# A change to a kernel

A Trainium2 kernel in raw Bass. Each change is traced through the code before it is run; then its result is given, and at the end why.

## The inputs

From the reference program:

~~~python
kernel_name = 'mk_vit_tower_d1_tok_img768_r4_e442e7'
~~~

The reference program's inputs, by name, type and shape:

~~~text
x: float32 [64, 3, 224, 224]
L0_tok_W: float32 [192, 768]
L0_tok_b: float32 [192]
L0_attn_qkv_w: float32 [576, 192]
L0_attn_qkv_b: float32 [576]
L0_attn_ln_g: float32 [192]
L0_attn_ln_b: float32 [192]
L0_ffn_W1: float32 [8, 768, 192]
L0_ffn_b1: float32 [8, 768]
L0_ffn_W2: float32 [8, 192, 768]
L0_ffn_b2: float32 [8, 192]
L0_ffn_Wr1: float32 [192, 192]
L0_ffn_br1: float32 [192]
L0_ffn_Wr2: float32 [8, 192]
L0_ffn_br2: float32 [8]
~~~

## The kernel

This version passes the check below. Parts that the changes do not touch are left out, as marked.

~~~python
from contextlib import ExitStack
import concourse.bass as bass
from concourse import mybir
F32 = mybir.dt.float32
F16 = mybir.dt.float16
BF16 = mybir.dt.bfloat16
U32 = mybir.dt.uint32
I32 = mybir.dt.int32
U16 = mybir.dt.uint16
ALU = mybir.AluOpType
ACT = mybir.ActivationFunctionType
AX = mybir.AxisListType
P = 128
IMAGES = 64
TOKENS = 196
DIM = 192
# ... lines 17 to 46 left out
EXPERTS = 8
HIDDEN = 768
FCH = HIDDEN // P
GT = 256
GTILES = GT // P
ROWS_ALL = IMAGES * TOKENS
FGROUPS = ROWS_ALL // GT
T = 512
TJ = T // P
NT = (2 * ROWS_ALL + EXPERTS * (T - 1)) // T
FULL = (2 * ROWS_ALL - EXPERTS * (T - 1) + T - 1) // T
CAP = ROWS_ALL
XROW = 2 * DIM
# ... lines 60 to 67 left out
LAG = 2
DEEP = 3
MID = 4
MID_PS = 3
RING = 8
SELECT = EXPERTS
# ... lines 74 to 79 stand in the diff
        eng.wait_ge(sem, value)
class Step:
    def __init__(self, body, kk, ahead):
# ... lines 83 to 91 left out
        self.before = body + (k // STEPS) // 2
# ... lines 93 to 98 left out
        self.before = body + k // 2
class Router:
    def __init__(self, nc, ctx):
        def sb(name, shape, dt=F32):
            return ctx.enter_context(nc.sbuf_tensor(name, shape, dt))
# ... lines 104 to 108 left out
        self.first_slot = sb("first_slot", [P, EXPERTS])
        self.carry = sb("carry", [P, EXPERTS])
        self.ones = sb("ones", [P, P], BF16)
        self.before = sb("before", [P, P], BF16)
# ... lines 113 to 126 left out
def attention_phase(nc, x_t, w_tok, w_qk_a, w_qk_b, w_v_a, w_v_b, b_tok, b_qk, b_v, ln_cols, row_consts, ident_in,
# ... lines 128 to 130 left out
    with ctx:
        def sb(name, shape, dt=F32):
            return ctx.enter_context(nc.sbuf_tensor(name, shape, dt))
        def ps(name, shape, dt=F32):
            return ctx.enter_context(nc.psum_tensor(name, shape, dt))
        def sem(name):
            return ctx.enter_context(nc.semaphore(name))
# ... lines 138 to 322 left out
        def _(sp):
# ... lines 324 to 361 left out
            def load_part(body, which):
                wait(sp, part_ready, 3 * body)
                def part(dram, r0, r1):
# ... lines 365 to 403 left out
            def step(body, kk):
                k = kk % STEPS
                if kk == -FILL:
                    sp.dma_start(wtok[:], w_tok).then_inc(wtok_in, 16)
                    load_x(Pair(0, 0, 0))
                    for dst, src in LOADS:
                        sp.dma_start(dst, src).then_inc(weights_in, 16)
                    load_x(Pair(0, 0, 1))
                    store_h(Pair(0, 0, 0))
                    load_x(Pair(0, 0, 2))
                    for low in range(2):
                        store_parts(Pair(0, 0, 0), low)
                    for g in range(GROUPS):
                        for low in range(2):
                            stack(Pair(0, 0, 0), low, g)
                    store_h(Pair(0, 0, 1))
                elif kk < 0:
                    return
                elif k == 0:
                    load_x(Pair(body, kk, 3))
                    load_h(Pair(body, kk, -1))
                elif k == 1:
                    if kk == 1 and not (isinstance(body, int) and body == 0):
                        store_part(body - 1)
                    elif kk == BODY_STEPS + 1:
                        store_part(body)
                    store_parts(Pair(body, kk, 1), 0)
                elif k == 2:
                    store_parts(Pair(body, kk, 1), 1)
                    for g in range(2):
                        for low in range(2):
                            stack(Pair(body, kk, 1), low, g)
                elif k == 3:
                    for low in range(2):
                        stack(Pair(body, kk, 1), low, 2)
                    store_y(Pair(body, kk, -1))
                elif k == 4:
                    store_h(Pair(body, kk, 2))
                elif k == 5:
                    store_rows(Pair(body, kk, -2))
                if kk == 3 and isinstance(body, int) and body == 0:
                    blank_memory()
                if kk == 10 and isinstance(body, int) and body == 1:
                    store_biases()
                if kk in (2, 4):
                    load_part(body, kk // 2 - 1)
# ... lines 450 to 460 left out
        def _(pe):
            pe.wait_ge(wtok_split, 2)
            def project_patches(pr, half, c, chunks=range(PCH)):
                if pr.there:
# ... lines 465 to 473 left out
                    for f in chunks:
                        nc.tensor.matmul(out, x_hi[:, f, tokens], wtok_h[:, f, :], start=(f == 0), stop=False)
                        nc.tensor.matmul(out, x_hi[:, f, tokens], wtok_l[:, f, :], start=False, stop=False)
                        ins = nc.tensor.matmul(out, x_lo[:, f, tokens], wtok_h[:, f, :], start=False,
# ... lines 478 to 488 left out
            def transpose_xn(pr, n):
                if pr.there:
# ... lines 491 to 493 left out
                    for c in range(TILES):
                        last = nc.tensor.transpose(bank[:, c * HALF:(c + 1) * HALF], xn[:, c, n, :],
# ... lines 496 to 510 left out
            def project_v(pr, im, tiles):
# ... lines 512 to 518 left out
                if pr.there:
                    for c in tiles:
# ... lines 521 to 527 left out
                        last = nc.tensor.matmul(out, x_b[:, tokens], wv_bl[:], start=False, stop=True)
                    if c == 1:
                        last.then_inc(p_ready[im], 1)
            def transpose_back(st):
                if st.there:
# ... lines 533 to 535 left out
                    for u in range(2):
                        last = nc.tensor.transpose(m_bank[0:HALF, u * P:(u + 1) * P],
# ... lines 538 to 542 left out
            def scores(st, heads):
                if st.there:
# ... lines 545 to 547 left out
                    for hh in heads:
                        head = HG * st.group + hh
                        wait(pe, max_ready, HG * st.s + hh - 1)
                        for u in range(2):
                            last = nc.tensor.matmul(s_bank[hh % 2][0:HALF, u, 0:TOKENS],
# ... lines 553 to 634 left out
            def step(body, kk):
                if kk == -FILL:
                    fill_pipeline()
                scores(Step(body, kk, LOOK), (0, 1))
                mix(Step(body, kk, -1))
                transpose_back(Step(body, kk, -2))
                scores_less_max(Step(body, kk, 0), (0, 1))
                scores(Step(body, kk, LOOK), (2, 3))
                if kk >= 0:
                    between_heads(body, kk)
                scores_less_max(Step(body, kk, 0), (2, 3))
                transpose_max(Step(body, kk, 1))
                if kk >= 0:
                    after_heads(body, kk)
# ... lines 649 to 857 left out
            def step(body, kk):
                k = kk % STEPS
                if kk == -FILL:
                    fill_pipeline()
                row_maxima(Step(body, kk, LOOK), (0, 1))
                normalise(Step(body, kk, -2))
                low_maxima(Step(body, kk, 1))
                if kk >= 0:
                    if k == 1:
                        take_low_plain(Pair(body, kk, 1))
                    elif k == 2:
                        take_h(Pair(body, kk, 2), 0)
                        statistics(Pair(body, kk, 2), 0)
                    elif k == 4:
                        take_v(Pair(body, kk, 1), 0)
                        take_v(Pair(body, kk, 1), 1)
                    elif k == 5:
                        split_low(Pair(body, kk, 2))
                row_maxima(Step(body, kk, LOOK), (2, 3))
                if kk >= 0:
                    if k == 0:
                        add_tilde(Pair(body, kk, 1))
                    elif k == 1:
                        take_low_tilde(Pair(body, kk, 1))
                    elif k == 2:
                        take_h(Pair(body, kk, 2), 1)
                        statistics(Pair(body, kk, 2), 1)
                    elif k == 3:
                        statistics_n(Pair(body, kk, -1))
                    elif k == 4:
                        take_xt_a(Pair(body, kk, 2))
                    if kk == 11:
                        low_part(body)
                    if kk == 4 and isinstance(body, int) and body == 1:
                        split_biases()
                    if kk == 10 and isinstance(body, int) and body == 0:
                        prepare_router()
# ... lines 895 to 1015 left out
            def step(body, kk):
                k = kk % STEPS
                if kk == -FILL:
                    fill_pipeline()
                copy_mixed(Step(body, kk, -1))
                high_maxima(Step(body, kk, 1))
                exponentials(Step(body, kk, 0), (0, 1))
                if k >= 3:
                    high_patches(Pair(body, kk, 3), k - 2)
                elif k == 0:
                    layernorm_n(Pair(body, kk, -2), (0, 1))
                elif k == 1:
                    take_high_tilde(Pair(body, kk, 1))
                exponentials(Step(body, kk, 0), (2, 3))
                copy_max_rows(Step(body, kk, 1))
                if k == 2:
                    high_patches(Pair(body, kk, 3), 0)
                if kk >= 0:
                    if k == 0:
                        take_high_plain(Pair(body, kk, 1))
                    elif k == 1:
                        layernorm_n(Pair(body, kk, -2), (2, 3))
                    elif k == 3:
                        high_rows(Pair(body, kk, -2))
                    elif k == 4:
                        take_xt_b(Pair(body, kk, 2))
                        split_high(Pair(body, kk, 2))
                    elif k == 5:
                        for i in range(BLOCKS):
                            take_qk(Pair(body, kk, 2), i)
                    if kk in (8, 9):
                        high_part(body, kk - 8)
            run_bodies(act, step)
        @block.gpsimd
        def _(pool):
# ... lines 1051 to 1061 left out
            def layernorm(pr):
                if pr.there:
# ... lines 1064 to 1069 left out
                    for n, f0, c0, nf in ((0, 0, 0, P), (1, P, 0, HI), (1, P, HI, HI)):
                        ins = nc.gpsimd.tensor_tensor(xn[:, :, n, c0:c0 + nf], centred[:, :, f0:f0 + nf],
# ... lines 1072 to 1112 left out
            def step(body, kk):
                k = kk % STEPS
                if kk == -FILL:
                    first, second = Pair(0, 0, 0), Pair(0, 0, 1)
                    split_patches(first, (0, 1, 2, 3))
                    split_patches(second, (0, 1))
                    pool.wait_ge(consts_set, CONSTS)
                    inverse_deviation(first)
                    layernorm(first)
                    split_patches(second, (2, 3))
                    add_beside(first)
                    inverse_deviation(second)
                    layernorm(second)
                    pool.wait_ge(setup_n, 4)
                    nc.gpsimd.affine_select(router.before[:], router.ones[:], [[1, P]], ALU.is_gt, 0.0, base=0,
                                            channel_multiplier=-1).then_inc(before_set, 1)
                if k == 0:
                    add_beside(Pair(body, kk, 1))
                    if Pair(body, kk, 1).there:
                        pool.wait_ge(tilde_ready, Pair(body, kk, 1).u + 1)
                    split_patches(Pair(body, kk, 2), (3,))
                elif k == 1:
                    if Pair(body, kk, 1).there:
                        pool.wait_ge(plain_lo_ready, Pair(body, kk, 1).u + 1)
                    sum_rows(Pair(body, kk, -1))
                elif k == 3:
                    if kk >= 0:
                        inverse_deviation(Pair(body, kk, 2))
                        layernorm(Pair(body, kk, 2))
                elif k == 4:
                    split_patches(Pair(body, kk, 3), (0,))
                    if kk >= 0:
                        inverse_deviation_n(Pair(body, kk, -1))
                        low_rows(Pair(body, kk, -2))
                elif k == 5:
                    if kk >= 0 and Pair(body, kk, 2).there:
                        pool.wait_ge(x_split, 4 * (Pair(body, kk, 2).u + 1))
                    split_patches(Pair(body, kk, 3), (1, 2))
# ... lines 1151 to 1157 stand in the diff
            return ctx.enter_context(nc.sbuf_tensor(name, shape, dt))
        def ps(name, shape, dt=F32):
            return ctx.enter_context(nc.psum_tensor(name, shape, dt))
        def sem(name):
            return ctx.enter_context(nc.semaphore(name))
        three = sb("three", [P, P], BF16)
        ids, first_slot, carry = router.ids, router.first_slot, router.carry
# ... lines 1165 to 1176 left out
        chosen = [sb(f"chosen{i}", [P, GTILES, EXPERTS], BF16) for i in range(2)]
        place = sb("place", [P, GTILES, EXPERTS])
# ... lines 1179 to 1189 left out
        expert_i = sb("expert_i", [P, NT], I32)
        base_i = sb("base_i", [P, NT], I32)
        counts = sb("counts", [P, EXPERTS])
        done = sb("done", [P, EXPERTS])
        tiles_i = sb("tiles_i", [P, EXPERTS], I32)
        tiles_s = sb("tiles_s", [P, EXPERTS], I32)
# ... lines 1196 to 1202 stand in the diff
        past_done = sb("past_done", [P, REST, EXPERTS])
        rest_f = sb("rest_f", [P, REST])
        start_f = sb("start_f", [P, REST])
        local = sb("local", [P, REST])
        is_expert = sb("is_expert", [P, REST, EXPERTS])
        count_f = sb("count_f", [P, REST])
# ... lines 1209 to 1212 left out
        low_row = sb("low_row", [P, REST])
        high_row = sb("high_row", [P, REST])
        above = sb("above", [P, REST, TJ])
        below = sb("below", [P, REST, TJ])
        valid = sb("valid", [P, REST, TJ])
        keep = sb("keep", [P, REST, TJ], I32)
        unused = sb("unused", [P, REST, TJ])
        instead = sb("instead", [P, REST, TJ], I32)
        wst = [sb(f"wst{i}", [P, 2, PACK], BF16) for i in range(DEEP)]
        xT = [sb(f"xT{i}", [P, 3, T], F16) for i in range(DEEP)]
# ... lines 1223 to 1228 stand in the diff
        mh = [sb(f"mh{i}", [P, T], BF16) for i in range(MID)]
        ml = [sb(f"ml{i}", [P, T], BF16) for i in range(MID)]
        y_out = [sb(f"y_out{i}", [P, TJ, DIM]) for i in range(2)]
        mid_bank = [ps(f"mid_bank{i}", [P, 512]) for i in range(MID_PS)]
        y_bank = [ps(f"y_bank{i}", [P, 2, 256]) for i in range(2)]
        x_bank = ps("x_bank", [P, 512]).bitcast(F16)[:, 0:3 * GT].rearrange("p (b n) -> p b n", b=3)
# ... lines 1235 to 1240 stand in the diff
        rows_set = sem("rows_set")
        rows_in = [sem(f"rows_in{i}") for i in range(RING)]
        token_ready = sem("token_ready")
# ... lines 1244 to 1252 left out
        placed = sem("placed")
        sent = [sem(f"sent{i}") for i in range(RING)]
        selected = sem("selected")
        plan = sem("plan")
# ... lines 1257 to 1260 left out
        gate_step = sem("gate_step")
        mid_ready = sem("mid_ready")
        mh_ready = sem("mh_ready")
        ml_ready = sem("ml_ready")
# ... lines 1265 to 1281 stand in the diff
            return 0 <= i < NT
        block = ctx.enter_context(nc.Block())
        @block.sync
        def _(sp):
            def load_rows(g):
                if group_there(g):
                    q = g % RING
                    wait(sp, sent[q], SENT * (g // RING))
                    sp.dma_start(row[q][:, :, 0:XROW], split_rows[g:g + 1].rearrange("o (p j) e -> p (o j) e", p=P)
                                 ).then_inc(rows_in[q], 16)
            def load_tile(i):
                q = i % DEEP
# ... lines 1294 to 1300 stand in the diff
                wait(sp, xe_ready, i - DEEP + 1)
                sp.dma_start(wst[q][:], packed.rearrange("(e t) p n -> e t p n", t=2)[bass.ds(e, 1)]
                             .rearrange("o t p n -> p (o t) n")).then_inc(w_in[q], 16)
                if i == 0:
                    for g in range(SELECT - 1):
                        sp.wait_ge(sent[g], SENT)
                last = i + SELECT - 1
                if last < FGROUPS:
                    sp.wait_ge(sent[last % RING], SENT * (last // RING + 1))
                sp.dma_start_transpose(xT[q][:].bitcast(U16), slots[bass.ds(at, T), 0:XROW]).then_inc(xT_in[q], 16)
                wait(sp, gate_step, gate_steps(i - DEEP + 1))
                wait(sp, added, 16 * TJ * (i - DEEP + 1))
# ... lines 1313 to 1317 left out
            for it in range(ITERATIONS):
                load_rows(it + AHEAD)
# ... lines 1320 to 1328 stand in the diff
                if group_there(g):
                    pe.wait_ge(rows_in[g % RING], 16 * (g // RING + 1))
                    wait(pe, xt_ready, g)
                    for b in range(3):
                        for j in range(GTILES):
                            last = nc.tensor.transpose(x_bank[:, b, j * P:(j + 1) * P],
                                                       row[g % RING][:, j, b * P:(b + 1) * P], router.ident16[:])
                    last.then_inc(xt_ps_ready, 1)
            def router_hidden(g):
                if group_there(g):
                    pe.wait_ge(xt_ready, g + 1)
                    wait(pe, rh_ready, 2 * g)
                    for n in range(2):
                        for b, x in enumerate((0, 1, 2, 0, 1)):
                            last = nc.tensor.matmul(r_bank[:, n, :], router.wr1[:, b, n * P:(n + 1) * P],
                                                    xt[g % 2][:, x, :], start=(b == 0), stop=(b == 4))
                    last.then_inc(r1_ready, 1)
            def router_scores(g):
                if group_there(g):
                    pe.wait_ge(rh_ready, 2 * (g + 1))
                    wait(pe, routed, ROUTE * (g - 1) + 1)
                    wait(pe, placed, PLACE * (g - 1) + 2)
                    for j in range(GTILES):
# ... lines 1352 to 1354 left out
                        last = nc.tensor.matmul(score_ps[:, j, :], rh[g % 2][:, 1, cols], router.wr2[1][:], start=False,
                                                stop=True)
                    last.then_inc(score_ps_ready, 1)
            def count(g):
                if group_there(g):
                    q = g % 2
                    pe.wait_ge(routed, ROUTE * (g + 1))
                    wait(pe, placed, PLACE * (g - 1) + 2)
                    nc.tensor.matmul(place_ps[:, 0, :], router.before[:], chosen[q][:, 0, :], start=True, stop=True)
                    nc.tensor.matmul(place_ps[:, 1, :], router.before[:], chosen[q][:, 1, :], start=True, stop=False)
                    nc.tensor.matmul(place_ps[:, 1, :], router.ones[:], chosen[q][:, 0, :], start=False, stop=True)
# ... lines 1366 to 1371 stand in the diff
                if c == 0:
                    pe.wait_ge(w_in[q], 16 * (i // DEEP + 1))
# ... lines 1374 to 1386 left out
            def project(n):
# ... lines 1388 to 1390 left out
                if c == 0:
                    wait(pe, evicted, TJ * i)
# ... lines 1393 to 1395 left out
                for j in range(TJ):
# ... lines 1397 to 1401 left out
                    last = nc.tensor.matmul(o, ml[n % MID][:, cols], high, start=False, stop=False,
                                            skip_group_check=True)
                if c == FCH - 1:
                    for j in range(TJ):
                        last = nc.tensor.matmul(y_bank[j // 2][:, j % 2, 0:DIM], three[:],
                                                wst[q][:, :, PACK - BIAS_COLS:], start=False, stop=True,
                                                skip_group_check=True)
                last.then_inc(used, 1)
            pe.wait_ge(consts_set, CONSTS)
            for it in range(ITERATIONS + 1):
                for c in range(FCH):
# ... lines 1413 to 1415 left out
                    if c == 0:
                        transpose_rows(it)
                    elif c == 1:
                        count(it - 1)
                    elif c == 2:
# ... lines 1421 to 1426 stand in the diff
        def _(dve):
            for s in range(RING):
# ... lines 1429 to 1437 left out
            def route(g):
                if group_there(g):
                    q = g % 2
                    dve.wait_ge(score_ps_ready, g + 1)
                    nc.vector.tensor_tensor(score[:], score_ps, router.br2[:], ALU.add).then_inc(routed, 1)
# ... lines 1443 to 1447 left out
                    nc.vector.tensor_tensor(gap[q][:], top[:, :, 1], top[:, :, 0], ALU.subtract).then_inc(routed, 1)
# ... lines 1449 to 1456 left out
                    shape = [P, GTILES, 2, EXPERTS]
# ... lines 1458 to 1463 left out
            def gates(g):
                if group_there(g):
# ... lines 1466 to 1472 left out
                    words = row[g % RING][:, :, XROW + 4:XROW + 8].bitcast(F32)
                    nc.vector.tensor_tensor(words[:, :, 1], expd[q][:], share[:], ALU.mult).then_inc(gates_ready, 1)
# ... lines 1475 to 1477 left out
            def find_place(g):
                if group_there(g):
                    q = g % 2
                    dve.wait_ge(place_ps_ready, g + 1)
                    nc.vector.tensor_tensor(place[:], place_ps[:, 0:GTILES, :],
                                            carry[:].unsqueeze(1).to_broadcast([P, GTILES, EXPERTS]), ALU.add
                                            ).then_inc(placed, 1)
                    dve.wait_ge(placed, PLACE * g + 1)
                    nc.vector.tensor_tensor(carry[:], place_ps[:, 2, :], carry[:], ALU.add).then_inc(placed, 1)
                    shape = [P, GTILES, 2, EXPERTS]
                    nc.vector.tensor_tensor(picked[:], onehot[q][:], place[:].unsqueeze(2).to_broadcast(shape), ALU.mult
                                            ).then_inc(placed, 1)
                    dve.wait_ge(placed, PLACE * g + 3)
                    nc.vector.reduce_sum(spot_f[:].unsqueeze(3), picked[:], AX.X).then_inc(placed, 1)
# ... lines 1492 to 1497 stand in the diff
                    dve.wait_ge(placed, PLACE * (i + SELECT - 1) + 2)
                    wait(dve, selected, base)
                    nc.vector.tensor_tensor(waiting[:], carry[:], taken[:], ALU.subtract).then_inc(selected, 1)
                    dve.wait_ge(selected, base + 1)
                    nc.vector.max(longest[:], waiting[:]).then_inc(selected, 1)
                    dve.wait_ge(selected, base + 2)
                    nc.vector.max_index(longest_at[:], longest[:], waiting[:]).then_inc(selected, 1)
                    dve.wait_ge(selected, base + 3)
                    nc.vector.tensor_copy(expert_f[:, i:i + 1], longest_at[:, 0:1]).then_inc(selected, 1)
                    nc.vector.tensor_copy(expert_i[:, i:i + 1], longest_at[:, 0:1]).then_inc(selected, 1)
                    dve.wait_ge(selected, base + 4)
                    nc.vector.tensor_scalar(is_longest[:], ids[:], expert_f[:, i:i + 1], None, ALU.is_equal
                                            ).then_inc(selected, 1)
                    dve.wait_ge(selected, base + 6)
                    nc.vector.tensor_tensor(starts[:], is_longest[:], taken[:], ALU.mult).then_inc(selected, 1)
                    nc.vector.scalar_tensor_tensor(taken[:], is_longest[:], float(T), taken[:], ALU.mult, ALU.add
                                                   ).then_inc(selected, 1)
                    dve.wait_ge(selected, base + 7)
                    nc.vector.reduce_sum(start[:], starts[:], AX.X).then_inc(selected, 1)
                    dve.wait_ge(selected, base + 9)
                    nc.vector.tensor_copy(base_i[:, i:i + 1], start[:]).then_inc(selected, 1)
            def plan_rest(part):
                def step(ins):
# ... lines 1521 to 1527 stand in the diff
                    step(nc.vector.tensor_tensor(done[:], taken[:], first_slot[:], ALU.subtract))
                    step(nc.vector.tensor_tensor(waiting[:], carry[:], taken[:], ALU.subtract))
                    dve.wait_ge(plan, 3)
                    step(nc.vector.tensor_scalar(tiles_i[:], waiting[:], float(T - 1), None, ALU.add))
                    dve.wait_ge(plan, 4)
                    step(nc.vector.tensor_scalar(tiles_s[:], tiles_i[:], 9, None, ALU.arith_shift_right))
                    dve.wait_ge(plan, 5)
                    step(nc.vector.tensor_copy(scan[0][:, 4:], tiles_s[:]))
                    dve.wait_ge(plan, 6)
                    for s, by in enumerate((1, 2, 4)):
                        step(nc.vector.tensor_tensor(scan[s + 1][:, 4:], scan[s][:, 4:],
                                                     scan[s][:, 4 - by:4 + EXPERTS - by], ALU.add))
                        dve.wait_ge(plan, 7 + s)
                elif part == 1:
                    numbers = tile_no[:].unsqueeze(2).to_broadcast(shape)
                    step(nc.vector.tensor_tensor(past[:], numbers, scan[3][:, 4:].unsqueeze(1).to_broadcast(shape),
                                                 ALU.is_ge))
                    dve.wait_ge(plan, 10)
# ... lines 1546 to 1548 left out
                    dve.wait_ge(plan, 12)
# ... lines 1550 to 1553 left out
                elif part == 2:
# ... lines 1555 to 1560 left out
                    dve.wait_ge(plan, 18)
                    step(nc.vector.reduce_sum(count_f[:].unsqueeze(2), past_count[:], AX.X))
                    step(nc.vector.reduce_sum(done_f[:].unsqueeze(2), past_done[:], AX.X))
                    dve.wait_ge(plan, 20)
                elif part == 3:
                    step(nc.vector.scalar_tensor_tensor(wanted[:], local[:], float(T), done_f[:], ALU.mult, ALU.add))
                    step(nc.vector.tensor_scalar(latest[:], count_f[:], float(T), 0.0, ALU.subtract, ALU.max))
                    dve.wait_ge(plan, 22)
                    step(nc.vector.tensor_tensor(offset[:], wanted[:], latest[:], ALU.min))
                    dve.wait_ge(plan, 23)
                    step(nc.vector.scalar_tensor_tensor(base_i[:, FULL:], expert_f[:, FULL:], float(CAP), offset[:],
                                                        ALU.mult, ALU.add))
                    step(nc.vector.tensor_copy(expert_i[:, FULL:], expert_f[:, FULL:]))
                    dve.wait_ge(plan, 25)
                elif part == 4:
                    shape = [P, REST, TJ]
                    step(nc.vector.tensor_tensor(low_row[:], wanted[:], offset[:], ALU.subtract))
# ... lines 1578 to 1596 stand in the diff
                nc.vector.scalar_tensor_tensor(ml[n % MID][:], mid_bank[n % MID_PS][:], 0.0, mh[n % MID][:],
                                               ALU.max, ALU.subtract).then_inc(ml_ready, 1)
            def tile_gates(i):
                q = i % 2
                words = tail[i % DEEP][:].rearrange("p j c -> p (j c)").bitcast(F32).rearrange("p (j c) -> p j c", j=TJ)
                token = tail[i % DEEP][:].rearrange("p j c -> p (j c)").bitcast(I32).rearrange("p (j c) -> p j c", j=TJ)
                base = gate_steps(i)
                dve.wait_ge(tail_in[i % DEEP], 16 * (i // DEEP + 1))
                if i == FULL:
                    dve.wait_ge(plan, PLAN)
                nc.vector.scalar_tensor_tensor(gate_m[:], words[:, :, 1], expert_f[:, i:i + 1], words[:, :, 2],
                                               ALU.is_equal, ALU.mult).then_inc(gate_step, 1)
                if i >= FULL:
                    nc.vector.tensor_tensor(kept[:], token[:, :, 0], keep[:, i - FULL, :], ALU.bitwise_and
                                            ).then_inc(gate_step, 1)
                    dve.wait_ge(gate_step, base + 2)
# ... lines 1613 to 1621 stand in the diff
                dve.wait_ge(gate_step, gate_steps(i + 1))
                wait(dve, added, 16 * TJ * (i - 1))
                for j in (2, 3):
                    nc.vector.tensor_scalar(y_out[q][:, j, :], y_bank[j // 2][:, j % 2, 0:DIM], gate[q][:, j:j + 1],
                                            None, ALU.mult).then_inc(evicted, 1)
            for it in range(ITERATIONS + 1):
                i = it - COMPUTE
                for c in range(FCH):
                    if tile_there(i):
                        take_low_mid(FCH * i + c)
                    if c == 0:
                        gates(it - 1)
                    elif c == 1:
                        if tile_there(i - 1):
                            evict(i - 1)
# ... lines 1637 to 1642 stand in the diff
                            tile_gates(i)
                    elif c == 5:
# ... lines 1645 to 1650 stand in the diff
                if group_there(g):
                    act.wait_ge(xt_ps_ready, g + 1)
                    wait(act, r1_ready, g - 1)
# ... lines 1654 to 1667 left out
            def copy_edge(i):
                if tile_there(i):
                    q = i % DEEP
                    act.wait_ge(xT_in[q], 16 * (i // DEEP + 1))
                    wait(act, used, FCH * (i - DEEP + 1))
# ... lines 1673 to 1677 left out
            def evict(i):
                q = i % 2
                act.wait_ge(used, FCH * (i + 1))
                act.wait_ge(gate_step, gate_steps(i + 1))
                wait(act, added, 16 * TJ * (i - 1))
# ... lines 1683 to 1701 left out
        @block.gpsimd
        def _(pool):
            nc.gpsimd.iota(tile_no[:], [[1, REST]], base=0, channel_multiplier=0,
# ... lines 1705 to 1712 stand in the diff
                    wait(pool, sent[g % RING], SENT * (g // RING))
                    nc.gpsimd.iota(row[g % RING][:, :, XROW:XROW + 2].bitcast(I32), [[1, GTILES], [0, 1]], base=GT * g,
                                   channel_multiplier=GTILES).then_inc(token_ready, 1)
            def send(g):
                if group_there(g):
                    pool.wait_ge(placed, PLACE * (g + 1))
# ... lines 1719 to 1726 left out
            def add_rows(i):
                if tile_there(i):
# ... lines 1729 to 1731 left out
                    pool.wait_ge(evicted, TJ * (i + 1))
                    pool.wait_ge(gate_step, gate_steps(i + 1))
                    wait(pool, added, 16 * TJ * i)
                    for j in range(TJ):
                        to = token[:, j, 0:1] if i < FULL else dest[q][:, j:j + 1].bitcast(U32)
                        nc.gpsimd.indirect_dma_start(
                            out=total_rows, out_offset=bass.IndirectOffsetOnAxis(ap=to, axis=0),
                            in_=y_out[q][:, j, :], in_offset=None, compute_op=ALU.add).then_inc(added, 16)
            for it in range(ITERATIONS + 1):
                number_tokens(it)
                add_rows(it - COMPUTE - 1)
                send(it - 1)
def build(nc, x_t, w_tok, w_qk_a, w_qk_b, w_v_a, w_v_b, b_tok, b_qk, b_v, ln_cols, row_consts, ident, w1_a, w1_b, w2, b1,
          wr1_a, wr1_b, br1, wr2_a, wr2_b, br2, b2, expert_ids, out):
# ... lines 1746 to 1752 stand in the diff
    with ExitStack() as ctx:
# ... lines 1754 to 1761 stand in the diff
    x = np.asarray(x).reshape(IMAGES, 3, 14, 16, 14, 16).transpose(0, 1, 2, 4, 5, 3)
    x = x.reshape(PAIRS, COLS, PCH, P).transpose(0, 3, 2, 1)
    order = np.arange(2 * DIM).reshape(2 * GROUPS, HG, 1, HEAD_DIM)
    order = np.broadcast_to(order, (2 * GROUPS, HG, 2, HEAD_DIM)).reshape(2 * GROUPS, P)
# ... lines 1766 to 1809 left out
    out = nc.dram_tensor("out_rows", (IMAGES * TOKENS, DIM), F32, kind="ExternalOutput").ap()
# ... lines 1811 to 1813 left out
~~~

## The check

Each version is built for the chip and then run in the instruction-level simulator with its race detector on. The run must end, and the outputs must be finite and agree with the reference within bounds. A version can fail by a data race, a semaphore race, a deadlock, NaN or inf, wrong values, a read of memory that it has not written, or a refusal by the build. The simulator fills memory that was never written with NaN and refuses most reads of bytes that still belong to an earlier tile. The race detector takes semaphore waits and drains, with what follows from them, as order. Queue order serves between TensorE's matmuls and transposes, except in the row-tile case below; on another engine it does not order a compute instruction's write after an earlier compute instruction's read, whatever the distance. It also counts as data races, when nothing orders them, two engines on one PSUM bank and 32-partition quadrant, reads included; two matmuls from different row tiles of one tiling mode into one bank and quadrant; and two Pool instructions in which different Q7 cores both read or both write the same 16 partitions, the cores being counted from each operand's start partition. A wait on an engine's compute instruction covers its earlier compute instructions. Most reads of SBUF or PSUM bytes last written under another tensor's name are refused, padding included.

## Change 1, to the kernel above

~~~diff
--- before.py
+++ after.py
@@ -74,6 +74,9 @@
 COMPUTE = SELECT + 2
 REST = NT - FULL
 AHEAD = 4
+SPARE_GROUPS = 2 * T // GT
+SPARE_TILES = SPARE_GROUPS * GTILES
+HOT = 3
 GATE_BLOCKS = 3
 def wait(eng, sem, value):
     if not isinstance(value, int) or value > 0:
@@ -1151,7 +1154,7 @@
                 if kk == 11:
                     low_part(body)
             run_bodies(pool, step)
-def expert_phase(nc, packed, slots, total_rows, split_rows, router, out):
+def expert_phase(nc, packed, slots, total_rows, split_rows, router):
     ctx = ExitStack()
     with ctx:
         def sb(name, shape, dt=F32):
@@ -1196,7 +1199,24 @@
         scan = [sb(f"scan{i}", [P, 4 + EXPERTS]) for i in range(4)]
         tile_no = sb("tile_no", [P, REST])
         row_no = sb("row_no", [P, TJ])
-        dummy_no = sb("dummy_no", [P, TJ])
+        lane_no = sb("lane_no", [P, P])
+        token_f = sb("token_f", [P, SPARE_TILES])
+        rank = sb("rank", [P, GTILES, EXPERTS])
+        away = sb("away", [P, GTILES, EXPERTS])
+        number = sb("number", [P, SPARE_TILES, EXPERTS])
+        hot = [sb(f"hot{i}", [P, SPARE_TILES, P], F16) for i in range(HOT)]
+        number_i = sb("number_i", [P, SPARE_TILES, EXPERTS], I32)
+        column_i = sb("column_i", [P, SPARE_TILES, EXPERTS], I32)
+        column = sb("column", [P, SPARE_TILES, EXPERTS])
+        lane = sb("lane", [P, SPARE_TILES, EXPERTS])
+        in_column = sb("in_column", [P, SPARE_TILES, EXPERTS, TJ])
+        listed = sb("listed", [P, SPARE_TILES, EXPERTS, TJ], F16)
+        other_row = sb("other_row", [P, EXPERTS, TJ])
+        past_other = sb("past_other", [P, REST, TJ, EXPERTS])
+        other_f = sb("other_f", [P, REST, TJ])
+        is_free = sb("is_free", [P, REST])
+        spread = sb("spread", [P, REST, TJ])
+        harmless = sb("harmless", [P, REST, TJ])
         past = sb("past", [P, REST, EXPERTS])
         past_tiles = sb("past_tiles", [P, REST, EXPERTS])
         past_count = sb("past_count", [P, REST, EXPERTS])
@@ -1223,6 +1243,7 @@
         xe = [sb(f"xe{i}", [HI + 3, T], F16) for i in range(DEEP)]
         tail = [sb(f"tail{i}", [P, TJ, TAIL], U16) for i in range(DEEP)]
         gate_m = sb("gate_m", [P, TJ])
+        gate_sum = sb("gate_sum", [P, TJ])
         gate = [sb(f"gate{i}", [P, TJ]) for i in range(2)]
         kept = sb("kept", [P, TJ], I32)
         dest = [sb(f"dest{i}", [P, TJ], I32) for i in range(2)]
@@ -1235,6 +1256,7 @@
         r_bank = ps("r_bank", [P, 2, GT])
         small_bank = ps("small_bank", [P, 512])
         score_ps = small_bank[:, 0:GTILES * EXPERTS].rearrange("p (j e) -> p j e", j=GTILES)
+        spare_ps = small_bank[:, 384:384 + EXPERTS * TJ].rearrange("p (e j) -> p e j", e=EXPERTS)
         place_ps = small_bank[:, 256:256 + 3 * EXPERTS].rearrange("p (j e) -> p j e", j=3)
         consts_set = sem("consts_set2")
         masks_set = sem("masks_set2")
@@ -1265,17 +1287,23 @@
         used = sem("used")
         evicted = sem("evicted")
         added = sem("added")
-        copied = sem("copied")
+        number_ready = sem("number_ready")
+        listed_ready = sem("listed_ready")
+        hot_ready = sem("hot_ready")
+        spares_ready = sem("spares_ready")
         CONSTS = 5
         ROUTE = 10
         GATES = 4
         PLACE = 5
         PICK = 10
-        PLAN = 31
+        TILES_KNOWN = 25
+        LISTED = 6
+        LIST_AT = 2 * COMPUTE
+        PLAN = 39
         SENT = 16 * 2 * GTILES
         ITERATIONS = NT + COMPUTE
         def gate_steps(i):
-            return 2 * min(i, FULL) + 4 * max(i - FULL, 0)
+            return 2 * min(i, FULL) + 5 * max(i - FULL, 0)
         def group_there(g):
             return 0 <= g < FGROUPS
         def tile_there(i):
@@ -1294,7 +1322,7 @@
                 if i < FULL:
                     sp.wait_ge(selected, PICK * (i + 1))
                 else:
-                    sp.wait_ge(plan, PLAN)
+                    sp.wait_ge(plan, TILES_KNOWN)
                 e = sp.value_load(expert_i[0:1, i:i + 1], min_val=0, max_val=EXPERTS - 1)
                 at = sp.value_load(base_i[0:1, i:i + 1], min_val=0, max_val=EXPERTS * CAP - T)
                 wait(sp, used, FCH * (i - DEEP + 1))
@@ -1320,9 +1348,6 @@
                 if tile_there(it - SELECT):
                     load_tile(it - SELECT)
             sp.wait_ge(added, 16 * TJ * NT)
-            sp.dma_start(out.rearrange("(a b) e -> a (b e)", b=16),
-                         total_rows[0:ROWS_ALL].rearrange("(a b) e -> a (b e)", b=16)).then_inc(copied, 16)
-            sp.wait_ge(copied, 16)
         @block.tensor
         def _(pe):
             def transpose_rows(g):
@@ -1366,6 +1391,14 @@
                     nc.tensor.matmul(place_ps[:, 2, :], router.ones[:], chosen[q][:, 0, :], start=True, stop=False)
                     nc.tensor.matmul(place_ps[:, 2, :], router.ones[:], chosen[q][:, 1, :], start=False, stop=True
                                      ).then_inc(place_ps_ready, 1)
+            def list_others(e):
+                if 0 <= e < EXPERTS:
+                    pe.wait_ge(placed, PLACE * FGROUPS)
+                    pe.wait_ge(hot_ready, e + 1)
+                    for b in range(SPARE_TILES):
+                        last = nc.tensor.matmul(spare_ps[:, e, :], hot[e % HOT][:, b, :], listed[:, b, e, :],
+                                                start=(b == 0), stop=(b == SPARE_TILES - 1))
+                    last.then_inc(spares_ready, 1)
             def hidden(n):
                 i, c = n // FCH, n % FCH
                 q = i % DEEP
@@ -1421,6 +1454,7 @@
                         router_hidden(it)
                     elif c == 4:
                         router_scores(it)
+                    list_others(FCH * (it - FULL - SELECT) + c - LAG)
                     if 0 <= n - LAG < FCH * NT:
                         project(n - LAG)
         @block.vector
@@ -1492,6 +1526,53 @@
                     dve.wait_ge(placed, PLACE * g + 4)
                     wait(dve, sent[g % RING], SENT * (g // RING))
                     nc.vector.tensor_copy(spot[g % RING][:], spot_f[:]).then_inc(placed, 1)
+            def number_others(g):
+                if 0 <= g < SPARE_GROUPS:
+                    shape = [P, GTILES, EXPERTS]
+                    if g == 0:
+                        dve.wait_ge(masks_set, 4)
+                    else:
+                        dve.wait_ge(number_ready, 3 * g)
+                    dve.wait_ge(placed, PLACE * g + 1)
+                    nc.vector.tensor_tensor(rank[:], place[:], first_slot[:].unsqueeze(1).to_broadcast(shape),
+                                            ALU.subtract).then_inc(number_ready, 1)
+                    dve.wait_ge(number_ready, 3 * g + 1)
+                    nc.vector.scalar_tensor_tensor(away[:], chosen[g % 2][:], 2.0 * ROWS_ALL, rank[:], ALU.mult,
+                                                   ALU.subtract).then_inc(number_ready, 1)
+                    dve.wait_ge(number_ready, 3 * g + 2)
+                    nc.vector.scalar_tensor_tensor(number[:, GTILES * g:GTILES * (g + 1), :], away[:], float(GT * g),
+                                                   row_no[:, 0:GTILES].unsqueeze(2).to_broadcast(shape), ALU.add, ALU.add
+                                                   ).then_inc(number_ready, 1)
+            def place_others(part):
+                shape = [P, SPARE_TILES, EXPERTS, TJ]
+                if part == 0:
+                    dve.wait_ge(number_ready, 3 * SPARE_GROUPS)
+                    nc.vector.tensor_copy(number_i[:], number[:]).then_inc(listed_ready, 1)
+                    dve.wait_ge(listed_ready, 1)
+                    nc.vector.tensor_scalar(column_i[:], number_i[:], 7, None, ALU.arith_shift_right
+                                            ).then_inc(listed_ready, 1)
+                    dve.wait_ge(listed_ready, 2)
+                    nc.vector.tensor_copy(column[:], column_i[:]).then_inc(listed_ready, 1)
+                elif part == 1:
+                    dve.wait_ge(listed_ready, 3)
+                    nc.vector.scalar_tensor_tensor(lane[:], column[:], -float(P), number[:], ALU.mult, ALU.add
+                                                   ).then_inc(listed_ready, 1)
+                    nc.vector.tensor_tensor(in_column[:], column[:].unsqueeze(3).to_broadcast(shape),
+                                            tile_no[:, 0:TJ].unsqueeze(1).unsqueeze(1).to_broadcast(shape),
+                                            ALU.is_equal).then_inc(listed_ready, 1)
+                elif part == 2:
+                    dve.wait_ge(listed_ready, LISTED - 1)
+                    nc.vector.tensor_tensor(listed[:], in_column[:],
+                                            token_f[:].unsqueeze(2).unsqueeze(2).to_broadcast(shape), ALU.mult
+                                            ).then_inc(listed_ready, 1)
+            def mark_others(e):
+                if 0 <= e < EXPERTS:
+                    shape = [P, SPARE_TILES, P]
+                    dve.wait_ge(listed_ready, LISTED)
+                    wait(dve, spares_ready, e - HOT + 1)
+                    nc.vector.tensor_tensor(hot[e % HOT][:], lane_no[:].unsqueeze(1).to_broadcast(shape),
+                                            lane[:, :, e:e + 1].to_broadcast(shape), ALU.is_equal
+                                            ).then_inc(hot_ready, 1)
             def select(i):
                 if 0 <= i < FULL:
                     base = PICK * i
@@ -1521,7 +1602,7 @@
                     ins.then_inc(plan, 1)
                 shape = [P, REST, EXPERTS]
                 if part == 0:
-                    dve.wait_ge(masks_set, 3)
+                    dve.wait_ge(masks_set, 4)
                     dve.wait_ge(placed, PLACE * FGROUPS)
                     dve.wait_ge(selected, PICK * FULL)
                     step(nc.vector.tensor_tensor(counts[:], carry[:], first_slot[:], ALU.subtract))
@@ -1578,19 +1659,39 @@
                     step(nc.vector.tensor_tensor(high_row[:], count_f[:], offset[:], ALU.subtract))
                     dve.wait_ge(plan, 27)
                     numbers = row_no[:].unsqueeze(1).to_broadcast(shape)
-                    nc.vector.tensor_tensor(above[:], numbers, low_row[:].unsqueeze(2).to_broadcast(shape), ALU.is_ge)
+                    step(nc.vector.tensor_tensor(above[:], numbers, low_row[:].unsqueeze(2).to_broadcast(shape),
+                                                 ALU.is_ge))
                     step(nc.vector.tensor_tensor(below[:], numbers, high_row[:].unsqueeze(2).to_broadcast(shape),
                                                  ALU.is_lt))
-                    dve.wait_ge(plan, 28)
-                    step(nc.vector.tensor_tensor(valid[:], above[:], below[:], ALU.mult))
                     dve.wait_ge(plan, 29)
                 elif part == 5:
+                    step(nc.vector.tensor_tensor(valid[:], above[:], below[:], ALU.mult))
+                    step(nc.vector.tensor_scalar(keep[:], below[:], -1.0, None, ALU.mult))
+                    step(nc.vector.tensor_scalar(unused[:], below[:], -1.0, 1.0, ALU.mult, ALU.add))
+                    step(nc.vector.tensor_scalar(is_free[:], rest_f[:], float(EXPERTS), None, ALU.is_ge))
+                    dve.wait_ge(plan, 33)
+            def plan_spare_rows(part):
+                def step(ins):
+                    ins.then_inc(plan, 1)
+                if part == 2:
+                    dve.wait_ge(spares_ready, EXPERTS)
+                    step(nc.vector.tensor_copy(other_row[:], spare_ps))
+                    dve.wait_ge(plan, 34)
+                elif part == 3:
+                    shape = [P, REST, TJ, EXPERTS]
+                    step(nc.vector.tensor_tensor(past_other[:], is_expert[:].unsqueeze(2).to_broadcast(shape),
+                                                 other_row[:].rearrange("p e j -> p j e").unsqueeze(1)
+                                                 .to_broadcast(shape), ALU.mult))
+                    dve.wait_ge(plan, 35)
+                    step(nc.vector.reduce_sum(other_f[:].unsqueeze(3), past_other[:], AX.X))
+                elif part == 4:
                     shape = [P, REST, TJ]
-                    nc.vector.tensor_scalar(keep[:], valid[:], -1.0, None, ALU.mult)
-                    step(nc.vector.tensor_scalar(unused[:], valid[:], -1.0, 1.0, ALU.mult, ALU.add))
-                    dve.wait_ge(plan, 30)
-                    step(nc.vector.tensor_tensor(instead[:], unused[:], dummy_no[:].unsqueeze(1).to_broadcast(shape),
-                                                 ALU.mult))
+                    step(nc.vector.tensor_tensor(spread[:], row_no[:].unsqueeze(1).to_broadcast(shape),
+                                                 is_free[:].unsqueeze(2).to_broadcast(shape), ALU.mult))
+                    dve.wait_ge(plan, 37)
+                    step(nc.vector.tensor_tensor(harmless[:], spread[:], other_f[:], ALU.add))
+                    dve.wait_ge(plan, 38)
+                    step(nc.vector.tensor_tensor(instead[:], unused[:], harmless[:], ALU.mult))
             def take_low_mid(n):
                 dve.wait_ge(mh_ready, n + 1)
                 wait(dve, used, n - MID + 1)
@@ -1613,9 +1714,13 @@
                     wait(dve, added, 16 * TJ * (i - 1))
                     nc.vector.tensor_tensor(dest[q][:], kept[:], instead[:, i - FULL, :], ALU.bitwise_or
                                             ).then_inc(gate_step, 1)
+                    nc.vector.tensor_tensor(gate_sum[:], gate_m[:], words[:, :, 3], ALU.add).then_inc(gate_step, 1)
+                    dve.wait_ge(gate_step, base + 4)
+                    nc.vector.tensor_tensor(gate[q][:], gate_sum[:], valid[:, i - FULL, :], ALU.mult
+                                            ).then_inc(gate_step, 1)
                 else:
                     dve.wait_ge(gate_step, base + 1)
-                nc.vector.tensor_tensor(gate[q][:], gate_m[:], words[:, :, 3], ALU.add).then_inc(gate_step, 1)
+                    nc.vector.tensor_tensor(gate[q][:], gate_m[:], words[:, :, 3], ALU.add).then_inc(gate_step, 1)
             def evict(i):
                 q = i % 2
                 dve.wait_ge(used, FCH * (i + 1))
@@ -1637,6 +1742,7 @@
                     elif c == 2:
                         find_place(it - 1)
                     elif c == 3:
+                        number_others(it - 1)
                         select(it - SELECT)
                     elif c == 4:
                         if tile_there(i):
@@ -1645,6 +1751,11 @@
                         route(it)
                     if it == FULL + SELECT:
                         plan_rest(c)
+                    elif it == FULL + SELECT + 1:
+                        plan_spare_rows(c)
+                    elif it == LIST_AT:
+                        place_others(c)
+                    mark_others(FCH * (it - FULL - SELECT) + c)
         @block.scalar
         def _(act):
             def take_xt(g):
@@ -1705,8 +1816,11 @@
                            allow_small_or_imprecise_dtypes=True).then_inc(masks_set, 1)
             nc.gpsimd.iota(row_no[:], [[P, TJ]], base=0, channel_multiplier=1,
                            allow_small_or_imprecise_dtypes=True).then_inc(masks_set, 1)
-            nc.gpsimd.iota(dummy_no[:], [[P, TJ]], base=ROWS_ALL, channel_multiplier=1,
+            nc.gpsimd.iota(lane_no[:], [[1, P]], base=0, channel_multiplier=0,
                            allow_small_or_imprecise_dtypes=True).then_inc(masks_set, 1)
+            nc.gpsimd.iota(token_f[:].rearrange("p (g j) -> p g j", g=SPARE_GROUPS), [[GT, SPARE_GROUPS], [1, GTILES]],
+                           base=0, channel_multiplier=GTILES, allow_small_or_imprecise_dtypes=True
+                           ).then_inc(masks_set, 1)
             pool.wait_ge(rows_set, RING)
             def number_tokens(g):
                 if group_there(g):
@@ -1746,7 +1860,6 @@
     packed = nc.dram_tensor("packed", (2 * EXPERTS, P, PACK), BF16).ap()
     slots = nc.dram_tensor("slots", (EXPERTS * CAP, ROW), U16).ap()
     stack_parts = nc.dram_tensor("stack_parts", (2, P, 2 * BLOCKS * COLS), F16).ap()
-    sums = nc.dram_tensor("sums", (ROWS_ALL + T, DIM), F32).ap()
     split = nc.dram_tensor("split_rows", (ROWS_ALL, XROW), F16).ap()
     def by_pair(rows):
         return rows.rearrange("(u c p) e -> u c p e", c=TILES, p=HALF)
@@ -1754,8 +1867,8 @@
         router = Router(nc, ctx)
         attention_phase(nc, x_t, w_tok, w_qk_a, w_qk_b, w_v_a, w_v_b, b_tok, b_qk, b_v, ln_cols, row_consts, ident,
                         w1_a, w1_b, w2, b1, wr1_a, wr1_b, br1, wr2_a, wr2_b, br2, b2, expert_ids, packed, slots,
-                        stack_parts, by_pair(sums[0:ROWS_ALL]), by_pair(split), router)
-        expert_phase(nc, packed, slots, sums, split.rearrange("(g t) e -> g t e", t=GT), router, out)
+                        stack_parts, by_pair(out), by_pair(split), router)
+        expert_phase(nc, packed, slots, out, split.rearrange("(g t) e -> g t e", t=GT), router)
 def layout(x, L0_tok_W, L0_tok_b, L0_attn_qkv_w, L0_attn_qkv_b, L0_attn_ln_g, L0_attn_ln_b, L0_ffn_W1, L0_ffn_b1,
            L0_ffn_W2, L0_ffn_b2, L0_ffn_Wr1, L0_ffn_br1, L0_ffn_Wr2, L0_ffn_br2):
     import numpy as np
~~~

### Trace

1. The hunks in order.
 - Constants SPARE_GROUPS, SPARE_TILES and HOT are added.
 - `expert_phase` loses `out`.
 - SBUF: `dummy_no` goes; `lane_no`, `token_f`, `rank`, `away`, `number`, three `hot`, `listed`, `other_row`, `gate_sum` and others arrive.
 - PSUM: `spare_ps` takes columns 384 to 415 of `small_bank`.
 - Semaphores: `copied` goes, four arrive; PLAN becomes 39, TILES_KNOWN is 25, `gate_steps` counts 5 per late tile.
 - SP waits 25 on `plan`; the final copy is removed.
 - PE gains `list_others`.
 - DVE gains `number_others`, `place_others`, `mark_others`, `plan_spare_rows`; parts 0, 4 and 5 of `plan_rest` and `tile_gates` change.
 - Pool fills `lane_no` and `token_f`.
 - `sums` is replaced by `out`.

2. Numbers. ROWS_ALL = 12544, NT = 29176 // 512 = 56, FULL = 21511 // 512 = 42, REST = 14, FGROUPS = 49, SPARE_GROUPS = 4, SPARE_TILES = 8, FCH = 6, COMPUTE = 10, LIST_AT = 20. `plan_rest` runs at it = 50 and `plan_spare_rows` at it = 51.

3. Does `plan` reach 39? Part 3 ends at 25, after `base_i` (24) and `expert_i` (25). Part 4 gives 26 and 27, then `above` 28 and `below` 29. Part 5: `valid` 30, `keep` 31, `unused` 32, `is_free` 33. Spare parts: copy 34, `past_other` 35, `other_f` 36, `spread` 37, `harmless` 38, `instead` 39. The wait for 37 before `harmless` covers 36. SP needs only `expert_i` and `base_i`, so 25 suffices. `tile_gates(42)` at it = 52 waits for 39. The count agrees.

4. Does `number_others` race on `place`? It reads `place` at it = g + 1, c = 3; `find_place(g + 1)` writes it one trip later, and DVE queue order does not protect a write after a read. `find_place(g + 1)` waits `place_ps_ready` g + 2, from PE `count(g + 1)`, which runs `pe.wait_ge(routed, ROUTE * (g + 2))`. Those increments come from `route(g + 1)` at it = g + 1, c = 5, after the read on DVE, and a wait covers earlier instructions. Ordered.

5. `chosen[g % 2]` has the same question: its next writer is `route(g + 2)`, which waits for `router_scores(g + 2)`, which waits `placed` at PLACE * (g + 1) + 2. That comes from `find_place(g + 1)` at it = g + 2, behind `number_others(g)`. `rank` and `away` are reused only after `number_ready` 3g. Each read of them follows a wait for its producer, 3g + 1 and 3g + 2.

6. Are the masks present? Pool's iotas give `tile_no` 1, `row_no` 2, `lane_no` 3, `token_f` 4. `number_others(0)` waits `masks_set` 4, and all later DVE users follow that wait. All four start at partition 0, so Q7 cores keep to their own partitions.

7. Are the numbers meaningful? `place` minus `first_slot` is the rank among chosen rows, in order p + 128j, as the `before` and `ones` matmuls count it. `number` is 256g + row_no − rank for an unchosen row, its rank among unchosen ones. A chosen row adds 25088, giving a column of 196 or more, never 0 to 3. `token_f` is 256g + 2p + j, matching the `(p j)` load. It stays at or below 1023, exact in F16. One term feeds each sum, so the matmul is exact. If an expert has fewer than 512 rows, at least 512 of the first 1024 tokens are unchosen, so the list is full whenever it is used.

8. `place_others` at it = 20: increments 3, then 5, then 6, each behind its wait, and `number_ready` is 12 by it = 4. The operands have three free dimensions, as the existing `[P, GTILES, 2, EXPERTS]` operations do; the Trainium skill's scalar-operand page describes the tensor-tensor layout as three 3-D patterns. All inputs start at partition 0.

9. `hot` reuse. `mark_others(e)` at DVE step e (from it = 50) waits `spares_ready` e − 2, which is `list_others(e − 3)` at PE step e − 1. `list_others(e)` at PE step e + 2 waits `hot_ready` e + 1. For e = 3: slot 0, `spares_ready` 1. For e = 7: slot 1, `spares_ready` 5, from expert 4. The slot is free by then.

10. Can these waits close a cycle? DVE at it = 51, c = 2 waits `spares_ready` 8, from PE at it = 51, c = 3. Before it PE does `hidden` for c = 3, whose three-bank ring frees with the c = 0 result; `take_low_mid` for c = 0 to 2 already ran on DVE. PE's `project` at c = 2 needs `evicted` of tile 40, and DVE evicts its half at c = 1. `list_others` stands before `project` in its trip. For e = 7 at DVE c = 1, PE need only reach c = 0. ACT's half of tile 40 depends on `gate_step` and `added` of earlier tiles. The exact `hidden` waits are left out, but the printed ring depths leave no DVE step later than c = 2 needed.

11. PSUM. `list_others` first waits `placed` 245, so `find_place(48)` and, before it, `route(48)` have left `small_bank`. Its eight matmuls run contiguously with `start` at b = 0. Per the Trainium skill's PSUM page, the start flag clears bits but not data over the bank, so finished columns of earlier experts survive. DVE reads `spare_ps` only after all eight groups. No two engines meet in that bank.

12. `tile_gates` for i ≥ 42: `gate_m`, `kept`, `dest`, `gate_sum`, `gate` are five increments. `base + 2` covers `gate_m`, `base + 4` covers `gate_sum`. The next tile's writes to `gate_sum`, `gate_m` and `kept` follow `evict(i)` at c = 1, which waits `gate_steps(i + 1)`. `gate[q]` is written after the `added` wait for tile i − 2. SP and ACT use the same function.

13. Destinations. A row below the count but already handled keeps its own token with gate times `valid` = 0, adding zero. A free tile has count 0, offset 0, all rows unused, `is_free` 1, so it adds zeros to distinct rows 0 to 511. Any other short tile pads from the unchosen list, distinct from its own tokens. The skill's DMA page warns that a repeated index in one accumulating DMA loses additions; none repeats. Tiles are separated by `wait(pool, added, 16 * TJ * i)`. Finite values in padding rows rest on `blank_memory`, whose body is left out.

14. Output. `out` receives the rows that went to `sums`, in the same shape without the T dummy rows, and `sp.wait_ge(added, 16 * TJ * NT)` remains. The removed `copied` wait served only the removed copy. New SBUF is about 12 KiB per partition, half of it `hot`; a total cannot be formed from the printed lines. PSUM is unchanged at eight banks.

15. No fault follows from the printed lines. The riskiest new access is the read of `place` in `number_others`, closed by `pe.wait_ge(routed, ROUTE * (g + 1))` in `count`. The forecast is a pass, with residual doubt over unseen lines.

Verdict before the run: it passes the check (chance of passing: 86 in 100).

### Result

The version passed the check. It also gave the right result on a Trainium2 chip.

## Why change 1 passed

A near version failed with a data race:

~~~text
RaceCondition: Single-core race (core 0)
READ(out_rows) without proper synchronization with prior op WRITE(out_rows) that updates added to 2784, but this READ only waited on added >= 2752. Both are SDMA packets (numbered per (queue, engine) ring, over the whole run, in the order their producers registered them): prior is packet #369 on SWDGE queue 0 (qPoolDynamic) engine 0; current is packet #370 on SWDGE queue 0 (qPoolDynamic) engine 0: same ring (engine 0), but no packet from #369 up to (not including) #370 carries DMB, and a bit on the later packet itself orders nothing before it. Remedy: DMB on the earlier packet (or one between  [cut]
[cut]
~~~

From that version to this one (the hunks that bear on the fault; 4 others are left out):

~~~diff
--- before.py
+++ after.py
@@ -75,7 +75,7 @@
 REST = NT - FULL
 AHEAD = 4
-SPARE_GROUPS = (T + P + GT - 1) // GT
+SPARE_GROUPS = 2 * T // GT
 SPARE_TILES = SPARE_GROUPS * GTILES
-HOT = 4
+HOT = 3
 GATE_BLOCKS = 3
 def wait(eng, sem, value):
@@ -1252,5 +1257,5 @@
         small_bank = ps("small_bank", [P, 512])
         score_ps = small_bank[:, 0:GTILES * EXPERTS].rearrange("p (j e) -> p j e", j=GTILES)
-        spare_ps = small_bank[:, 384:384 + EXPERTS]
+        spare_ps = small_bank[:, 384:384 + EXPERTS * TJ].rearrange("p (e j) -> p e j", e=EXPERTS)
         place_ps = small_bank[:, 256:256 + 3 * EXPERTS].rearrange("p (j e) -> p j e", j=3)
         consts_set = sem("consts_set2")
@@ -1389,5 +1397,5 @@
                     pe.wait_ge(hot_ready, e + 1)
                     for b in range(SPARE_TILES):
-                        last = nc.tensor.matmul(spare_ps[:, e:e + 1], hot[e % HOT][:, b, :], token16[:, b:b + 1],
+                        last = nc.tensor.matmul(spare_ps[:, e, :], hot[e % HOT][:, b, :], listed[:, b, e, :],
                                                 start=(b == 0), stop=(b == SPARE_TILES - 1))
                     last.then_inc(spares_ready, 1)
@@ -1524,24 +1532,45 @@
                     if g == 0:
                         dve.wait_ge(masks_set, 4)
-                        nc.vector.tensor_copy(token16[:], token_f[:]).then_inc(number_ready, 1)
                     else:
-                        dve.wait_ge(number_ready, 3 * g + 1)
+                        dve.wait_ge(number_ready, 3 * g)
                     dve.wait_ge(placed, PLACE * g + 1)
                     nc.vector.tensor_tensor(rank[:], place[:], first_slot[:].unsqueeze(1).to_broadcast(shape),
                                             ALU.subtract).then_inc(number_ready, 1)
-                    dve.wait_ge(number_ready, 3 * g + 2)
+                    dve.wait_ge(number_ready, 3 * g + 1)
                     nc.vector.scalar_tensor_tensor(away[:], chosen[g % 2][:], 2.0 * ROWS_ALL, rank[:], ALU.mult,
                                                    ALU.subtract).then_inc(number_ready, 1)
-                    dve.wait_ge(number_ready, 3 * g + 3)
+                    dve.wait_ge(number_ready, 3 * g + 2)
                     nc.vector.scalar_tensor_tensor(number[:, GTILES * g:GTILES * (g + 1), :], away[:], float(GT * g),
                                                    row_no[:, 0:GTILES].unsqueeze(2).to_broadcast(shape), ALU.add, ALU.add
                                                    ).then_inc(number_ready, 1)
+            def place_others(part):
+                shape = [P, SPARE_TILES, EXPERTS, TJ]
+                if part == 0:
+                    dve.wait_ge(number_ready, 3 * SPARE_GROUPS)
+                    nc.vector.tensor_copy(number_i[:], number[:]).then_inc(listed_ready, 1)
+                    dve.wait_ge(listed_ready, 1)
+                    nc.vector.tensor_scalar(column_i[:], number_i[:], 7, None, ALU.arith_shift_right
+                                            ).then_inc(listed_ready, 1)
+                    dve.wait_ge(listed_ready, 2)
+                    nc.vector.tensor_copy(column[:], column_i[:]).then_inc(listed_ready, 1)
+                elif part == 1:
+                    dve.wait_ge(listed_ready, 3)
+                    nc.vector.scalar_tensor_tensor(lane[:], column[:], -float(P), number[:], ALU.mult, ALU.add
+                                                   ).then_inc(listed_ready, 1)
+                    nc.vector.tensor_tensor(in_column[:], column[:].unsqueeze(3).to_broadcast(shape),
+                                            tile_no[:, 0:TJ].unsqueeze(1).unsqueeze(1).to_broadcast(shape),
+                                            ALU.is_equal).then_inc(listed_ready, 1)
+                elif part == 2:
+                    dve.wait_ge(listed_ready, LISTED - 1)
+                    nc.vector.tensor_tensor(listed[:], in_column[:],
+                                            token_f[:].unsqueeze(2).unsqueeze(2).to_broadcast(shape), ALU.mult
+                                            ).then_inc(listed_ready, 1)
             def mark_others(e):
                 if 0 <= e < EXPERTS:
                     shape = [P, SPARE_TILES, P]
-                    dve.wait_ge(number_ready, 3 * SPARE_GROUPS + 1)
+                    dve.wait_ge(listed_ready, LISTED)
                     wait(dve, spares_ready, e - HOT + 1)
                     nc.vector.tensor_tensor(hot[e % HOT][:], lane_no[:].unsqueeze(1).to_broadcast(shape),
-                                            number[:, :, e:e + 1].to_broadcast(shape), ALU.is_equal
+                                            lane[:, :, e:e + 1].to_broadcast(shape), ALU.is_equal
                                             ).then_inc(hot_ready, 1)
             def select(i):
@@ -1650,8 +1679,10 @@
                     dve.wait_ge(plan, 34)
                 elif part == 3:
-                    step(nc.vector.tensor_tensor(past_other[:], is_expert[:], other_row[:].unsqueeze(1)
-                                                 .to_broadcast([P, REST, EXPERTS]), ALU.mult))
+                    shape = [P, REST, TJ, EXPERTS]
+                    step(nc.vector.tensor_tensor(past_other[:], is_expert[:].unsqueeze(2).to_broadcast(shape),
+                                                 other_row[:].rearrange("p e j -> p j e").unsqueeze(1)
+                                                 .to_broadcast(shape), ALU.mult))
                     dve.wait_ge(plan, 35)
-                    step(nc.vector.reduce_sum(other_f[:].unsqueeze(2), past_other[:], AX.X))
+                    step(nc.vector.reduce_sum(other_f[:].unsqueeze(3), past_other[:], AX.X))
                 elif part == 4:
                     shape = [P, REST, TJ]
@@ -1659,6 +1690,5 @@
                                                  is_free[:].unsqueeze(2).to_broadcast(shape), ALU.mult))
                     dve.wait_ge(plan, 37)
-                    step(nc.vector.tensor_tensor(harmless[:], spread[:], other_f[:].unsqueeze(2).to_broadcast(shape),
-                                                 ALU.add))
+                    step(nc.vector.tensor_tensor(harmless[:], spread[:], other_f[:], ALU.add))
                     dve.wait_ge(plan, 38)
                     step(nc.vector.tensor_tensor(instead[:], unused[:], harmless[:], ALU.mult))
~~~

The riskiest place is the loop `for j in range(TJ)` in `add_rows`. It issues four accumulating scatters into `out_rows` with no wait between them; only `wait(pool, added, 16 * TJ * i)` separates tiles. So all 512 destinations of a tile must differ.

The near version broke this. It kept one token per lane and expert (`other_row` of `[P, EXPERTS]`), and `harmless` repeated it over j with `other_f[:].unsqueeze(2).to_broadcast(shape)`. In the message, 2752 = 16·4·43 is the wait of tile 43, and 2784 is its j = 1 scatter; the reader is likely j = 2 on the same padded rows.

Now `column` and `in_column` sort the unchosen tokens of rank below 512 by that rank into TJ columns. `listed` and `spare_ps[:, e, :]` carry them, and `other_f` has its own value per j. Outside free tiles, padding occurs only when the tile's expert has fewer than 512 rows. Then more than 512 of the first `2 * T` = 1024 tokens are unchosen, so the list is full. Own rows are chosen tokens and differ from these. Free tiles take `row_no`, 0 to 511.

The deciding rule is in the message and in the skill's DMA page: before an accumulate touches bytes that an earlier DMA writes, that write must be known complete, as by a wait on the earlier DMA's semaphore, and the same ring alone does not order the accumulate's read after that write. The version also gave the right result on the chip; no chip run of the near one is shown.

The trace in hindsight. The forecast was right. Step 13 decided it, with step 7 supplying the full list: padding distinct within the tile and from the tile's own tokens, and waits only between tiles. It did not spell out that the four scatters of one tile have no wait between them, which is the point the near version shows.

Step 10 rested on the left-out waits of `hidden`, step 13 on the left-out body of `blank_memory`, and step 14 on an SBUF total that cannot be formed. The pass settles these for the simulator: no deadlock, no NaN, and the build found space. The correct chip result agrees.

To carry over. When padding rows of a scatter-add are redirected to real output rows, check that destinations differ across all the DMAs issued between two semaphore waits, not only within one DMA, and that enough distinct harmless rows exist.
